# A change to a kernel

A Trainium2 kernel in raw Bass. Each change is traced through the code before it is run; then its result is given, and at the end why.

## The inputs

The reference program's inputs, by name, type and shape:

~~~text
x: float32 [6250, 256]
src: int32 [200000]
dst: int32 [200000]
edge_attr_64: float32 [200000, 64]
edge_weight: float32 [200000]
L0_gnn_weight: float32 [256, 256]
L0_gnn_attn_l: float32 [4, 64]
L0_gnn_attn_r: float32 [4, 64]
L1_gnn_ln_g: float32 [256]
L1_gnn_ln_b: float32 [256]
L1_gnn_Wq: float32 [256, 256]
L1_gnn_bq: float32 [256]
L1_gnn_Wk: float32 [256, 256]
L1_gnn_bk: float32 [256]
L1_gnn_Wv: float32 [256, 256]
L1_gnn_bv: float32 [256]
L1_gnn_Wo: float32 [256, 256]
L1_gnn_bo: float32 [256]
L1_gnn_Wdk: float32 [256, 64]
L1_gnn_bdk: float32 [256]
L1_gnn_Wdv: float32 [256, 64]
L1_gnn_bdv: float32 [256]
~~~

## The kernel

This version passes the check below. Parts that the changes do not touch are left out, as marked.

~~~python
import math
from contextlib import ExitStack
import concourse.bass as bass
from concourse import mybir
P = 128
F32 = mybir.dt.float32
F32R = mybir.dt.float32r
BF16 = mybir.dt.bfloat16
I32 = mybir.dt.int32
U32 = mybir.dt.uint32
ALU = mybir.AluOpType
ACT = mybir.ActivationFunctionType
AX = mybir.AxisListType
EPS = 1e-5
BIASED = 20
SLOPE = 0.01
CUTOFF = 5.0
H = 256
HEADS = 4
DH = H // HEADS
R = 64
LOT = 10
GROUP = 4
SPAN = P * GROUP
BLOCK_TILES = 16
BLOCK = P * BLOCK_TILES
def gnn_kernel(nc, x, x_turned, src_tiles, dst_tiles, edge_weight_tiles, src_first, dst_first, attr_groups, n_edges,
               weight, attn_l, attn_r, ln_g, ln_b, wqkv_t, bqkv, wo_t, bo, wd_t, bd, out):
    N = x.shape[0]
    BLOCKS = src_tiles.shape[1] // BLOCK_TILES
    TILES = -(-N // P)
    NP = (TILES + 1) * P
    FULL, REST = N // P, N % P
    TAB = H + 2 * HEADS
    SPARE_TILES, SPARE_ROWS = divmod(BLOCKS * BLOCK - n_edges, P)
    assert SPARE_TILES <= BLOCKS
    xt_tab = nc.dram_tensor("xt_tab", (TILES * P, TAB), F32, kind="Internal").ap()
    left_tab = nc.dram_tensor("left_tab", (TILES * P, HEADS), F32, kind="Internal").ap()
    q_tab = nc.dram_tensor("q_tab", (NP, 2 * H), F32, kind="Internal").ap()
    kv_tab = nc.dram_tensor("kv_tab", (TILES * P, 2 * H), F32, kind="Internal").ap()
    sum_tab = nc.dram_tensor("sum_tab", (NP, H), F32, kind="Internal").ap()
    with ExitStack() as top:
        def keep(name, shape, dt):
            return top.enter_context(nc.sbuf_tensor(name, shape, dt))
# ... lines 45 to 68 left out
        with nc.cleanup_on_exit(), ExitStack() as ctx:
            def sb(name, shape, dt):
                return ctx.enter_context(nc.sbuf_tensor(name, shape, dt))
            def psum(name, shape, dt):
                return ctx.enter_context(nc.psum_tensor(name, shape, dt))
            def sem(name):
                return nc.alloc_semaphore(name=name)
# ... lines 76 to 78 left out
            SLOTS = 6
# ... lines 80 to 118 left out
            PAIRS = range(0, TILES, 2)
            LOTS = LOT // 2
            stored = [sem(f"stored{j}") for j in range(LOTS)]
            projected, projected_copied = sem("projected"), sem("projected_copied")
            with nc.Block() as block:
                @block.sync
                def _(sp):
                    def load(i):
                        part = pieces[i]
                        first, end = part[0] * P, min((part[-1] + 1) * P, N)
                        sp.dma_start(x_t[:, :, first:end], x_turned[:, first:end].rearrange("(k p) n -> p k n", p=P)).then_inc(landed[i], 16)
# ... lines 130 to 156 left out
                def _(pool):
# ... lines 158 to 182 left out
                    pool.wait_ge(small_landed, 16 * 4)
                    nc.gpsimd.tensor_scalar(bo_half[:], bo_rep[:], half_one[:], no_shift[:], ALU.mult, ALU.add).then_inc(half_ready, 1)
                    pool.wait_ge(half_ready, 1)
                @block.scalar
                def _(act):
                    nc.scalar.preload_act_table(ACT.Sin)
                    def copy_projected(t):
                        act.wait_ge(projected, t + 1)
                        if t >= LOT:
                            act.wait_ge(stored[t % LOT // 2], 32 * (t // LOT))
                        nc.scalar.copy(xt_out[:, t % LOT, :], xt_ps[:, t % SLOTS, 0:TAB]).then_inc(projected_copied, 1)
                    def round_weights():
                        act.wait_ge(wd_landed, 64)
                        nc.scalar.copy(wd_hi_lo[:], wd_raw[:]).then_inc(wd_rounded, 1)
                        nc.scalar.copy(wd_bias[0:R, :], wd_raw[0:R, :]).then_inc(wd_rounded, 1)
                        nc.scalar.copy(wd_bias[R:P, :], bd_raw[R:P, :]).then_inc(wd_rounded, 1)
                    def sine():
                        act.wait_ge(angle_ready, 1)
                        nc.scalar.activation(dist[:], wrapped[:], ACT.Sin, bias=half_pi[:], scale=-math.pi / CUTOFF).then_inc(sine_ready, 1)
# ... lines 202 to 209 left out
                    def bias_products():
                        pe.wait_ge(b_ready, 1)
                        pe.wait_ge(bias_landed, 32)
                        for part, (a, b) in enumerate(((0, 512), (512, 768))):
                            for k in range(2):
                                last = nc.tensor.matmul(bias_ps[part][:, 0:b - a], b_wide[:, k, :], wqkv[:, k, a:b], start=(k == 0), stop=(k == 1))
                            last.then_inc(bias_done, 1)
# ... lines 217 to 230 left out
                def _(dve):
                    count = [0]
                    def then(ins):
                        count[0] += 1
                        ins.then_inc(dve_step, 1)
                        dve.wait_ge(dve_step, count[0])
# ... lines 237 to 265 left out
                    then(nc.vector.tensor_reduce(ends[:, 0, :], by_block, AX.X, ALU.min))
                    nc.vector.tensor_scalar(ends[:, 0, :], ends[:, 0, :], -1.0, None, ALU.mult).then_inc(ends_ready, 1)
                    dve.wait_ge(ends_ready, 2)
                    if SPARE_TILES:
# ... lines 270 to 280 left out
                    then(nc.vector.tensor_scalar(wrapped[:], wrapped[:], -CUTOFF, None, ALU.add))
                    nc.vector.scalar_tensor_tensor(out=wrapped[:], in0=wrapped[:], scalar=-1.0, in1=wrapped[:], op0=ALU.mult, op1=ALU.max).then_inc(angle_ready, 1)
                    dve.wait_ge(bias_done, 2)
                    nc.vector.scalar_tensor_tensor(out=every_row[:, 0:512], in0=bqkv_rep[:, 0:512], scalar=1.0 / H, in1=bias_ps[0][:], op0=ALU.mult, op1=ALU.add)
# ... lines 285 to 306 left out
                    then(nc.vector.tensor_scalar(dist[:], dist[:], -0.5, 0.5, ALU.mult, ALU.add))
                    nc.vector.tensor_tensor(cut[:], cut[:], dist[:], ALU.mult)
        layer0(nc, dict(
            x=x, x_sb=x_sb, ident=ident, wqkv=wqkv, bo_half=bo_half, first_idx=first_idx,
# ... lines 311 to 317 left out
class Scope:
    def __init__(self, nc, ctx, prefix):
        self.nc, self.ctx, self.prefix = nc, ctx, prefix
    def sb(self, name, shape, dt):
        return self.ctx.enter_context(self.nc.sbuf_tensor(self.prefix + name, shape, dt))
    def psum(self, name, shape, dt):
        return self.ctx.enter_context(self.nc.psum_tensor(self.prefix + name, shape, dt))
    def sem(self, name):
        return self.nc.alloc_semaphore(name=self.prefix + name)
    def sems(self, name, n):
        return [self.sem(f"{name}{j}") for j in range(n)]
def layer0(nc, shared):
# ... lines 330 to 332 left out
    C = 5
    HEAD = (2, 3, 3, 4)
    EARLY = len(HEAD)
    LATER, LAST = divmod(TILES - sum(HEAD), C)
    SIZES = HEAD + (C,) * LATER + ((LAST,) if LAST else ())
    CHUNKS = len(SIZES)
    STARTS = [sum(SIZES[:g]) for g in range(CHUNKS)]
    assert sum(SIZES) == TILES
    CHUNK_OF = [g for g in range(CHUNKS) for _ in range(SIZES[g])]
    RING = 2 * C
    DST_RING = 3 * C
    OUT = 6
    SLOTS = 3
    with nc.cleanup_on_exit(), ExitStack() as ctx:
        scope = Scope(nc, ctx, "l0_")
        sb, psum, sem, sems = scope.sb, scope.psum, scope.sem, scope.sems
        by_src = sb("by_src", [P, TILES, HEADS], F32)
        by_dst = sb("by_dst", [P, DST_RING, TAB], F32)
# ... lines 351 to 374 left out
        turned_ps = psum("turned_ps", [P, 2, 512], F32)
        q_ps = psum("q_ps", [P, SLOTS, 512], F32)
        kv_ps = psum("kv_ps", [P, SLOTS, 2 * H], F32)
        src_landed, dst_landed, x_landed = sems("src_landed", CHUNKS), sems("dst_landed", CHUNKS), sems("x_landed", CHUNKS)
        scored, leaked, topped, centred, exped, totalled, inverted, alpha_ready = (
            sem(n) for n in ("scored", "leaked", "topped", "centred", "exped", "totalled", "inverted", "alpha_ready"))
# ... lines 381 to 385 left out
        turned, turned_copied, q_done, kv_done, q_high, q_low, kv_copied = (
            sem(n) for n in ("turned", "turned_copied", "q_done", "kv_done", "q_high", "q_low", "kv_copied"))
        q_stored, kv_stored = sems("q_stored", OUT), sems("kv_stored", OUT)
        ones_ready, biased = sem("ones_ready"), sem("biased")
        def chunk(g):
            return range(STARTS[g], STARTS[g] + SIZES[g]) if 0 <= g < CHUNKS else range(0)
        def rows(t):
            return slice(t * P, (t + 1) * P)
        zeroed = sem("zeroed")
        blank = [range(a, min(a + 2, TILES + 1)) for a in range(0, TILES + 1, 2)]
        def x_loads(g):
            return len({(t + 1) * P <= x.shape[0] for t in chunk(g)})
        with nc.Block() as block:
            @block.gpsimd
            def _(pool):
# ... lines 401 to 409 left out
                for g in range(CHUNKS):
                    for i, t in enumerate(chunk(g)):
                        pool.wait_ge(normed_ready, t + 1)
                        nc.gpsimd.tensor_scalar(x_sb[:, t, :], x_sb[:, t, :], rstd[:, g, 0, i:i + 1], shift[:, g, 0, i:i + 1],
                                                ALU.mult, ALU.add).then_inc(x1_ready, 1)
                        if t >= TILES - BIASED // 2:
                            first = 2 * (t - TILES + BIASED // 2)
                            pool.wait_ge(x1_ready, first + 2)
                            for u in (first, first + 1):
                                nc.gpsimd.tensor_tensor(x_sb[:, u, :], x_sb[:, u, :], bo_half[:], ALU.add).then_inc(biased, 1)
                pool.wait_ge(x1_ready, TILES)
                pool.wait_ge(biased, BIASED)
            @block.sync
            def _(sp):
# ... lines 424 to 431 left out
                for t in range(TILES):
                    sp.wait_ge(kv_copied, t + 1)
                    sp.dma_start(kv_tab[rows(t), :], kv_out[:, t % OUT, :]).then_inc(kv_stored[t % OUT], 16)
                    sp.wait_ge(q_low, t + 1)
                    sp.dma_start(q_tab[rows(t), :], q_out[:, t % OUT, :].bitcast(F32)).then_inc(q_stored[t % OUT], 16)
                    if t + len(blank) >= TILES:
                        part = blank[t + len(blank) - TILES]
# ... lines 439 to 445 left out
            def _(pe):
                def turn_tile(t):
                    pe.wait_ge(normed_ready, t + 1)
                    if t >= 2:
                        pe.wait_ge(turned_copied, t - 1)
                    for k in range(2):
                        last = nc.tensor.transpose(turned_ps[:, t % 2, k * P:(k + 1) * P], normed[:, t % RING, k * P:(k + 1) * P], ident[:])
                    last.then_inc(turned, 1)
                for t in range(TILES):
# ... lines 455 to 462 left out
                    for k in range(2):
                        last = nc.tensor.matmul(q_ps[:, t % SLOTS, 0:H], normed_t[:, t % SLOTS, k * P:(k + 1) * P], wqkv[:, k, 0:H],
                                                start=(k == 0), stop=(k == 1))
                    last.then_inc(q_done, 1)
# ... lines 467 to 473 left out
            def _(act):
                def copy_turned(t):
                    act.wait_ge(turned, t + 1)
                    if t >= SLOTS:
                        act.wait_ge(kv_done, t - SLOTS + 1)
                    nc.scalar.activation(normed_t[:, t % SLOTS, :], turned_ps[:, t % 2, 0:H], ACT.Identity, bias=ones[:]).then_inc(turned_copied, 1)
                def round_q(t):
                    act.wait_ge(q_done, t + 1)
                    if t >= OUT:
                        act.wait_ge(q_stored[t % OUT], 16 * (t // OUT))
                    nc.scalar.copy(q_out[:, t % OUT, 0:H], q_ps[:, t % SLOTS, 0:H]).then_inc(q_high, 1)
                def copy_kv(t):
                    act.wait_ge(kv_done, t + 1)
                    if t >= OUT:
                        act.wait_ge(kv_stored[t % OUT], 16 * (t // OUT))
                    nc.scalar.copy(kv_out[:, t % OUT, :], kv_ps[:, t % SLOTS, :]).then_inc(kv_copied, 1)
                def evacuate(t):
                    if 0 <= t < TILES:
                        copy_turned(t)
                    if 0 <= t - 2 < TILES:
                        round_q(t - 2)
                        copy_kv(t - 2)
                def probabilities(g):
                    act.wait_ge(centred, g + 1)
                    if g >= 2:
                        act.wait_ge(alpha_ready, g - 1)
                    nc.scalar.activation(prob[:, g % 2, 0:SIZES[g], :], score[:, g % 2, 0:SIZES[g], :], ACT.Exp).then_inc(exped, 1)
                def root(g):
                    act.wait_ge(inverse_ready, g + 1)
                    nc.scalar.activation(rstd[:, g, :, 0:SIZES[g]], inverse[:, g, :, 0:SIZES[g]], ACT.Sqrt).then_inc(rstd_ready, 1)
                def second_norm(g, i):
                    t = STARTS[g] + i
                    if i == 0:
                        act.wait_ge(shift_ready, g + 1)
                    if t >= RING:
                        act.wait_ge(turned, t - RING + 1)
                    nc.scalar.activation(normed[:, t % RING, :], x_sb[:, t, :], ACT.Identity,
                                         bias=shift[:, g, 1, i:i + 1], scale=rstd[:, g, 1, i:i + 1]).then_inc(normed_ready, 1)
# ... lines 512 to 536 left out
            def _(dve):
                def low_q(t):
                    if 0 <= t < TILES:
                        dve.wait_ge(q_high, t + 1)
                        if t >= OUT:
                            dve.wait_ge(q_stored[t % OUT], 16 * (t // OUT))
                        nc.vector.tensor_tensor(q_out[:, t % OUT, H:2 * H], q_ps[:, t % SLOTS, 0:H], q_out[:, t % OUT, 0:H], ALU.subtract).then_inc(q_low, 1)
                def queries(tiles):
                    for t in tiles:
                        low_q(t - 3)
                def scores(g):
# ... lines 548 to 553 left out
                    while at < n:
                        t = STARTS[g] + at
                        first = t % DST_RING
                        m = min(n - at, DST_RING - first)
                        last = nc.vector.tensor_tensor(score[:, s, at:at + m, :], by_src[:, t:t + m, :], by_dst[:, first:first + m, H + HEADS:], ALU.add)
                        at += m
                    last.then_inc(scored, 1)
                    dve.wait_ge(scored, g + 1)
                    nc.vector.scalar_tensor_tensor(out=leaky[:, s, 0:n, :], in0=score[:, s, 0:n, :], scalar=SLOPE, in1=score[:, s, 0:n, :],
                                                   op0=ALU.mult, op1=ALU.max).then_inc(leaked, 1)
                def centre(g):
                    s, n = g % 2, SIZES[g]
                    dve.wait_ge(leaked, g + 1)
                    nc.vector.tensor_reduce(top_score[:, s, 0:n], leaky[:, s, 0:n, :], AX.X, ALU.max).then_inc(topped, 1)
                    dve.wait_ge(topped, g + 1)
                    nc.vector.tensor_tensor(score[:, s, 0:n, :], leaky[:, s, 0:n, :], top_score[:, s, 0:n].unsqueeze(2).broadcast_to([P, n, HEADS]),
                                            ALU.subtract).then_inc(centred, 1)
                def alphas(g):
                    s, n = g % 2, SIZES[g]
                    dve.wait_ge(exped, g + 1)
                    nc.vector.tensor_reduce(total[:, s, 0:n], prob[:, s, 0:n, :], AX.X, ALU.add).then_inc(totalled, 1)
                    dve.wait_ge(totalled, g + 1)
                    nc.vector.reciprocal(inverted_total[:, s, 0:n], total[:, s, 0:n]).then_inc(inverted, 1)
                    dve.wait_ge(inverted, g + 1)
                    nc.vector.tensor_tensor(alpha[:, s, 0:n, :], prob[:, s, 0:n, :], inverted_total[:, s, 0:n].unsqueeze(2).broadcast_to([P, n, HEADS]),
                                            ALU.mult).then_inc(alpha_ready, 1)
                def mix(g, meanwhile):
                    n = SIZES[g]
                    for i in range(n + 5):
                        if i < n:
# ... lines 584 to 586 left out
                            nc.vector.tensor_tensor(weighed[:, t % 3, :].rearrange("p (h d) -> p h d", h=HEADS),
                                                    by_dst[:, t % DST_RING, 0:H].rearrange("p (h d) -> p h d", h=HEADS),
                                                    alpha[:, g % 2, i, :].unsqueeze(2).broadcast_to([P, HEADS, DH]), ALU.mult).then_inc(weighed_ready, 1)
                        if 0 <= i - 1 < n:
                            t = STARTS[g] + i - 1
                            dve.wait_ge(weighed_ready, t + 1)
                            nc.vector.tensor_tensor(halved[:, t % 3, :], weighed[:, t % 3, 0:2 * DH], weighed[:, t % 3, 2 * DH:], ALU.add).then_inc(halved_ready, 1)
                        if 0 <= i - 2 < n:
                            t = STARTS[g] + i - 2
                            dve.wait_ge(halved_ready, t + 1)
                            nc.vector.tensor_tensor(mixed[:, t % 3, :], halved[:, t % 3, 0:DH], halved[:, t % 3, DH:], ALU.add).then_inc(mixed_ready, 1)
                        if 0 <= i - 3 < n:
                            t = STARTS[g] + i - 3
# ... lines 600 to 602 left out
                            nc.vector.tensor_tensor(x_sb[:, t, :].rearrange("p (h d) -> p h d", h=HEADS),
                                                    x_sb[:, t, :].rearrange("p (h d) -> p h d", h=HEADS),
                                                    mixed[:, t % 3, :].unsqueeze(1).broadcast_to([P, HEADS, DH]), ALU.add).then_inc(sum_ready, 1)
                        if 0 <= i - 4 < n:
                            t = STARTS[g] + i - 4
# ... lines 608 to 619 left out
                def invert(g):
                    n = SIZES[g]
                    dve.wait_ge(var_ready, g + 1)
                    nc.vector.tensor_scalar(padded_var[:, g, 0:n], mean_var[:, g, 0:n, 1], EPS, None, ALU.add).then_inc(padded, 1)
                    dve.wait_ge(padded, g + 1)
                    nc.vector.reciprocal(inverse[:, g, 0, 0:n], padded_var[:, g, 0:n]).then_inc(first_inverse, 1)
                    dve.wait_ge(first_inverse, g + 1)
                    nc.vector.tensor_tensor(unit_var[:, g, 0:n], mean_var[:, g, 0:n, 1], inverse[:, g, 0, 0:n], ALU.mult).then_inc(unit_ready, 1)
                    dve.wait_ge(unit_ready, g + 1)
                    nc.vector.tensor_scalar(padded_unit[:, g, 0:n], unit_var[:, g, 0:n], EPS, None, ALU.add).then_inc(unit_padded, 1)
                    dve.wait_ge(unit_padded, g + 1)
                    nc.vector.reciprocal(unit_inverse[:, g, 0:n], padded_unit[:, g, 0:n]).then_inc(unit_inverted, 1)
                    dve.wait_ge(unit_inverted, g + 1)
                    nc.vector.tensor_tensor(inverse[:, g, 1, 0:n], inverse[:, g, 0, 0:n], unit_inverse[:, g, 0:n], ALU.mult).then_inc(inverse_ready, 1)
                def shifts(g):
                    n = SIZES[g]
                    dve.wait_ge(rstd_ready, g + 1)
                    nc.vector.scalar_tensor_tensor(out=shift[:, g, :, 0:n], in0=mean_var[:, g, 0:n, 0].unsqueeze(1).broadcast_to([P, 2, n]), scalar=-1.0,
                                                   in1=rstd[:, g, :, 0:n], op0=ALU.mult, op1=ALU.mult).then_inc(shift_ready, 1)
                nc.vector.memset(ones[:], 1.0).then_inc(ones_ready, 1)
                late = []
                for g in range(CHUNKS + 1):
# ... lines 642 to 650 left out
                    if g < CHUNKS:
# ... lines 652 to 654 left out
                        if g < EARLY:
                            scores(g + 1)
                            centre(g + 1)
                    else:
                        queries(leaving[1:3])
                    queries(leaving[3:4])
                queries(late)
                queries(range(TILES, TILES + 3))
class Visits:
    KINDS = {"cur": (3, 1), "prev": (2, 1), "prev2": (1, 1), "now16": (16, 16), "next16": (32, 16), "now32": (32, 32), "late32": (16, 32)}
    def __init__(self, eng, name, kinds):
        self.eng, self.kinds = eng, kinds.split()
        self.cur, self.prev, self.prev2, self.now16, self.next16, self.now32, self.late32 = (
            eng.alloc_register(f"{name}_{x}") if x in self.kinds else None
            for x in ("cur", "prev", "prev2", "now16", "next16", "now32", "late32"))
        for register, kind in self.registers():
            eng.reg_mov(register, self.KINDS[kind][0])
    def registers(self):
        every = {"cur": self.cur, "prev": self.prev, "prev2": self.prev2, "now16": self.now16, "next16": self.next16,
                 "now32": self.now32, "late32": self.late32}
        return [(every[kind], kind) for kind in self.kinds]
    def of(self, c, lag):
        return self.cur if c >= lag else self.prev
    def of_last(self, c, lag):
        assert c >= lag
        return self.prev
    def before(self, c, lag):
        return self.prev if c >= lag else self.prev2
    def step(self):
        for register, kind in self.registers():
            self.eng.reg_add(register, register, self.KINDS[kind][1])
def edge_stage(nc, shared):
    ident_bf, iota, steps, src_tiles, dst_f, cut, window_f, walk, total, wd_hi_lo, wd_bias = (
        shared[n] for n in ("ident_bf", "iota", "steps", "src_tiles", "dst_f", "cut", "window_f", "walk", "total", "wd_hi_lo", "wd_bias"))
    q_tab, kv_tab, sum_tab, attr_groups, NP, N, BLOCKS = (
        shared[n] for n in ("q_tab", "kv_tab", "sum_tab", "attr_groups", "NP", "N", "BLOCKS"))
    high, low, q_win, hot, hot_t, weighed_hot = (shared[n] for n in ("high", "low", "q_win", "hot", "hot_t", "weighed_hot"))
    G = GROUP
    GROUPS = BLOCK_TILES // G
    HALF = BLOCK_TILES // 2
    with nc.cleanup_on_exit(), ExitStack() as ctx:
        scope = Scope(nc, ctx, "e_")
        sb, psum, sem, sems = scope.sb, scope.psum, scope.sem, scope.sems
        attr = sb("attr", [P, GROUPS, SPAN], F32)
        idx = sb("idx", [P, BLOCK_TILES], I32)
        kv = sb("kv", [P, BLOCK_TILES, 2 * H], F32)
        q_next = sb("q_next", [P, 2 * H], F32)
        place = sb("place", [P, BLOCK_TILES], BF16)
        gated = sb("gated", [P, BLOCK_TILES, 2 * H], F32)
        dot = sb("dot", [P, BLOCK_TILES], F32)
        silu_dot = sb("silu_dot", [P, BLOCK_TILES], F32)
        cut_now = sb("cut_now", [P, BLOCK_TILES], F32)
        attn = sb("attn", [P, BLOCK_TILES], F32)
        sums = sb("sums", [P, H], F32)
        prior = sb("prior", [P, H], F32)
        gate_ps = psum("gate_ps", [P, G, 2 * H], F32)
        q_ps = psum("q_ps", [P, G, H], F32)
        hot_ps = psum("hot_ps", [P, 2 * G, P], BF16)
        sum_ps = psum("sum_ps", [P, 2 * H], F32)
        attr_landed, idx_landed, q_landed = sems("attr_landed", GROUPS), sems("idx_landed", 2), sem("q_landed")
        q_ready, idx_free = sem("q_ready"), sems("idx_free", 2)
        kv_landed = [sems(f"kv_landed{i}_", 2) for i in range(GROUPS)]
        stored, prior_landed, all_stored = sem("stored"), sem("prior_landed"), sem("all_stored")
        high_ready, low_ready, hot_ready, turned, hot_t_ready = (
            sems(n, GROUPS) for n in ("high_ready", "low_ready", "hot_ready", "turned", "hot_t_ready"))
        gate_done, silu_ready, q_done, gated_ready, dotted, weighed_ready = (
            [sems(f"{n}{i}_", 2) for i in range(GROUPS)]
            for n in ("gate_done", "silu_ready", "q_done", "gated_ready", "dotted", "weighed_ready"))
        silu_dot_ready, attn_ready, summed = (sems(n, GROUPS) for n in ("silu_dot_ready", "attn_ready", "summed"))
        place_ready, cut_ready, sums_ready = sem("place_ready"), sem("cut_ready"), sem("sums_ready")
        go, row_ready, rest_zero, pool_ready, act_ready, dve_ready = (
            sem(n) for n in ("go", "row_ready", "rest_zero", "pool_ready", "act_ready", "dve_ready"))
        FEW = 2
        first_row = sb("first_row", [FEW, 1], I32)
        def visits(eng, t):
            return eng.value_load(walk[0:1, 0, bass.ds(t, 1)], min_val=1, max_val=-(-N // P))
        def all_visits(eng):
            return eng.value_load(total[0:1, 0:1], min_val=BLOCKS, max_val=BLOCKS * -(-N // P))
        def window_row(eng, first, r):
            return nc.s_assert_within(first + r * P, 0, NP - P,
                                      skip_runtime_bounds_check_because="a window starts at or below the largest dst")
        def slot(c, lag):
            return (c - lag) % GROUPS
        def pair(s, p):
            return slice(s * G + 2 * p, s * G + 2 * p + 2)
        def preset(eng, group, lag):
            for i, s in enumerate(group):
                eng.sem_inc(s, 2 if i + lag < GROUPS else 1)
        with nc.Block() as block:
            @block.sync
            def _(sp):
                visit = Visits(sp, "sp_e", "prev prev2 now16 next16")
                row_before, row_before2 = sp.alloc_register("sp_row_before"), sp.alloc_register("sp_row_before2")
                sp.reg_mov(row_before, 0)
                sp.reg_mov(row_before2, 0)
                def load_attr(c, t):
                    sp.wait_ge(go, 1)
                    sp.wait_ge(low_ready[c], visit.prev)
                    part = attr_groups[bass.ds(t * (GROUPS * R) + c * R, R), :]
                    sp.dma_start(attr[0:R, c, :], part).then_inc(attr_landed[c], 16)
                    sp.dma_start(attr[R:P, c, :], part).then_inc(attr_landed[c], 16)
                def load_idx(half, t):
                    sp.wait_ge(go, 1)
                    sp.wait_ge(idx_free[half], visit.prev)
                    sp.dma_start(idx[:, half * HALF:(half + 1) * HALF],
                                 src_tiles[:, bass.ds(t * BLOCK_TILES + half * HALF, HALF)]).then_inc(idx_landed[half], 16)
                def rows_of(register):
                    row = nc.s_assert_within(sp.snap(register), 0, NP - P,
                                             skip_runtime_bounds_check_because="it is a window's first row")
                    return sum_tab[bass.ds(row, P), :]
                def store_sums(taken, register):
                    sp.wait_ge(go, 1)
                    sp.wait_ge(sums_ready, taken)
                    sp.dma_start(rows_of(register), sums[:]).then_inc(stored, 16)
                def load_prior(register):
                    sp.wait_ge(go, 1)
                    sp.wait_ge(stored, visit.now16)
                    sp.dma_start(prior[:], rows_of(register)).then_inc(prior_landed, 16)
# ... lines 773 to 796 left out
            def _(pool):
# ... lines 798 to 801 left out
                FREED = 3
                AHEAD = 10
                def gather(k):
                    pool.indirect_dma_start(kv[:, k, :], None, kv_tab,
                                            bass.IndirectOffsetOnAxis(ap=idx[:, k:k + 1], axis=0)).then_inc(kv_landed[k // G][k % G // 2], 16)
                def gather_half(half):
                    pool.wait_ge(go, 1)
                    pool.wait_ge(idx_landed[half], visit.now16)
                    for k in range(half * HALF, (half + 1) * HALF):
                        if k % 2 == 0:
                            nearer = (k - AHEAD) % BLOCK_TILES
                            pool.wait_ge(go, 1)
                            pool.wait_ge(gated_ready[nearer // G][nearer % G // 2], visit.of(k, AHEAD))
                            pool.wait_ge(go, 1)
                            pool.wait_ge(gated_ready[k // G][k % G // 2], visit.prev)
                        gather(k)
                        if k == half * HALF + FREED - 1:
                            before = 1 - half
                            for s in (2 * before, 2 * before + 1):
                                for p in range(2):
                                    pool.wait_ge(kv_landed[s][p], visit.now32 if half else visit.late32)
                            pool.sem_inc(idx_free[before], 1)
                nc.gpsimd.memset(first_row[:], 0).then_inc(row_ready, 1)
# ... lines 825 to 836 left out
            def _(pe):
                visit = Visits(pe, "pe_e", "cur prev prev2")
                preset(pe, turned, 0)
                for p in range(2):
                    preset(pe, [s[p] for s in gate_done], 1)
                    preset(pe, [s[p] for s in q_done], 1)
                preset(pe, summed, 4)
                def segment_sum(c, p):
                    pe.wait_ge(weighed_ready[c][p], visit.prev)
                    if c == 0 and p == 0:
                        pe.wait_ge(sums_ready, visit.prev2)
                    for k in (2 * p, 2 * p + 1):
                        last = nc.tensor.matmul(sum_ps[:, 0:H], weighed_hot[:, c % 2, k, :], gated[:, c * G + k, H:2 * H],
                                                start=(c == 0 and k == 0), stop=(c == GROUPS - 1 and k == G - 1))
                    if p == 1:
                        last.then_inc(summed[c], 1)
                def gates(c, p):
                    s = slot(c, 1)
                    if p == 0:
                        pe.wait_ge(low_ready[s], visit.of(c, 1))
                    pe.wait_ge(gated_ready[slot(c, 2)][p], visit.of(c, 2))
                    for k in (2 * p, 2 * p + 1):
                        cols = slice(k * P, (k + 1) * P)
                        nc.tensor.matmul(gate_ps[:, k, :], high[:, s % 2, cols], wd_hi_lo[:], start=True, stop=False)
                        last = nc.tensor.matmul(gate_ps[:, k, :], low[:, s % 2, cols], wd_bias[:], start=False, stop=True)
                    last.then_inc(gate_done[s][p], 1)
                def turn_hot(c):
                    pe.wait_ge(hot_ready[c], visit.cur)
                    pe.wait_ge(hot_t_ready[slot(c, 1)], visit.of(c, 1))
                    for k in range(G):
                        last = nc.tensor.transpose(hot_ps[:, k, :], hot[:, c, :, k], ident_bf[:])
                    last.then_inc(turned[c], 1)
                def gather_q(c, p, of):
                    s = slot(c, 1)
                    if p == 0:
                        pe.wait_ge(hot_t_ready[s], of(c, 1))
                        if s == 0:
                            pe.wait_ge(q_ready, visit.cur)
                    pe.wait_ge(dotted[slot(c, 2)][p], of(c, 2))
                    for k in (2 * p, 2 * p + 1):
                        nc.tensor.matmul(q_ps[:, k, :], hot_t[:, s % 2, k, :], q_win[:, 0:H], start=True, stop=False)
                        last = nc.tensor.matmul(q_ps[:, k, :], hot_t[:, s % 2, k, :], q_win[:, H:2 * H], start=False, stop=True)
                    last.then_inc(q_done[s][p], 1)
                pe.wait_ge(dve_ready, 1)
                pe.wait_ge(act_ready, 1)
                with pe.Fori(0, all_visits(pe)):
                    for c in range(GROUPS):
                        gates(c, 0)
                        gates(c, 1)
                        segment_sum(c, 0)
                        segment_sum(c, 1)
                        turn_hot(c)
                        of = visit.of
                        if c == GROUPS - 1:
                            visit.step()
                            of = visit.of_last
                        gather_q(c, 0, of)
                        gather_q(c, 1, of)
                for c in range(GROUPS):
                    for p in range(2):
                        segment_sum(c, p)
                        if c == 0:
                            gates(c, p)
                            gather_q(c, p, visit.of)
            @block.scalar
            def _(act):
                visit = Visits(act, "act_e", "cur prev prev2 now16 now32")
                preset(act, high_ready, 0)
                preset(act, hot_t_ready, 0)
                preset(act, silu_dot_ready, 3)
                act.sem_inc(q_ready, 2)
                for p in range(2):
                    preset(act, [s[p] for s in silu_ready], 1)
                    preset(act, [s[p] for s in weighed_ready], 3)
                def silu_of_dot(c):
                    s = slot(c, 3)
                    act.wait_ge(dotted[s][1], visit.of(c, 3))
                    nc.scalar.activation(silu_dot[:, s * G:(s + 1) * G], dot[:, s * G:(s + 1) * G], ACT.Silu).then_inc(silu_dot_ready[s], 1)
                def round_attr(c):
                    act.wait_ge(attr_landed[c], visit.now32)
                    act.wait_ge(gate_done[slot(c, 2)][1], visit.of(c, 2))
                    nc.scalar.copy(high[:, c % 2, :], attr[:, c, :]).then_inc(high_ready[c], 1)
                def silu(c, p):
                    s = slot(c, 1)
                    act.wait_ge(gate_done[s][p], visit.of(c, 1))
                    nc.scalar.activation(gate_ps[:, 2 * p:2 * p + 2, :], gate_ps[:, 2 * p:2 * p + 2, :], ACT.Silu).then_inc(silu_ready[s][p], 1)
                def take_window():
                    act.wait_ge(q_landed, visit.now16)
                    act.wait_ge(q_done[GROUPS - 1][1], visit.prev)
                    nc.scalar.copy(q_win[:], q_next[:]).then_inc(q_ready, 1)
                def weigh(c):
                    s = slot(c, 3)
                    act.wait_ge(attn_ready[s], visit.of(c, 3))
                    if c == 0:
                        act.wait_ge(summed[GROUPS - 1], visit.prev2)
                    else:
                        act.wait_ge(summed[c - 1], visit.prev)
                    for k in range(G):
                        last = nc.scalar.activation(weighed_hot[:, s % 2, k, :], hot[:, s, :, k], ACT.Copy, scale=attn[:, s * G + k:s * G + k + 1])
                        if k % 2:
                            last.then_inc(weighed_ready[s][k // 2], 1)
                def copy_hot(c):
                    act.wait_ge(turned[c], visit.cur)
                    act.wait_ge(q_done[slot(c, 2)][1], visit.of(c, 2))
                    nc.scalar.copy(hot_t[:, c % 2, :, :], hot_ps[:, 0:G, :]).then_inc(hot_t_ready[c], 1)
                for k in range(0, G, 2):
                    last = nc.scalar.copy(gate_ps[:, k:k + 2, :], weighed_hot[:].rearrange("p a k n -> p a (k n)"))
                last.then_inc(act_ready, 1)
                nc.scalar.preload_act_table(ACT.Silu)
                act.wait_ge(dve_ready, 1)
                with act.Fori(0, all_visits(act)):
                    for c in range(GROUPS):
                        silu_of_dot(c)
                        if c == 1:
                            take_window()
                        round_attr(c)
                        silu(c, 0)
                        silu(c, 1)
                        weigh(c)
                        copy_hot(c)
                    visit.step()
                for c in range(GROUPS - 1):
                    silu_of_dot(c)
                    if c == 0:
                        silu(c, 0)
                        silu(c, 1)
                    weigh(c)
            @block.vector
            def _(dve):
                nc.vector.memset(kv[:, 3 * G:BLOCK_TILES, :], 0.0).then_inc(rest_zero, 1)
                visit = Visits(dve, "dve_e", "cur prev now16 now32 late32")
                preset(dve, low_ready, 0)
                preset(dve, hot_ready, 0)
                preset(dve, attn_ready, 3)
                for p in range(2):
                    preset(dve, [s[p] for s in gated_ready], 2)
                    preset(dve, [s[p] for s in dotted], 2)
                dve.sem_inc(place_ready, 2)
                dve.sem_inc(cut_ready, 2)
                nc.vector.memset(sums[:], 0.0).then_inc(sums_ready, 1)
                for t in (dot, silu_dot, attn, cut_now):
                    nc.vector.memset(t[:], 0.0)
                for t in (gated[:, 0:2 * G, H:2 * H], q_ps[:]):
                    last = nc.vector.memset(t, 0.0)
                last.then_inc(dve_ready, 1)
                def gate_rows(c, p):
                    s = slot(c, 2)
                    dve.wait_ge(kv_landed[s][p], visit.now32 if c >= 2 else visit.late32)
                    dve.wait_ge(silu_ready[s][p], visit.of(c, 2))
                    nc.vector.tensor_tensor(gated[:, pair(s, p), :], kv[:, pair(s, p), :], gate_ps[:, 2 * p:2 * p + 2, :],
                                            ALU.mult).then_inc(gated_ready[s][p], 1)
                def dot_rows(c, p):
                    s = slot(c, 2)
                    dve.wait_ge(gated_ready[s][p], visit.of(c, 2))
                    dve.wait_ge(q_done[s][p], visit.of(c, 2))
                    for k in (2 * p, 2 * p + 1):
                        rows = gated[:, s * G + k, 0:H]
                        last = nc.vector.tensor_tensor_reduce(rows, rows, q_ps[:, k, :], 1.0, 0.0,
                                                              ALU.mult, ALU.add, dot[:, s * G + k:s * G + k + 1])
                    last.then_inc(dotted[s][p], 1)
                def attend(c):
                    s = slot(c, 3)
                    cols = slice(s * G, (s + 1) * G)
                    if c == 3:
                        dve.wait_ge(cut_ready, visit.cur)
                    dve.wait_ge(silu_dot_ready[s], visit.of(c, 3))
                    nc.vector.tensor_tensor(attn[:, cols], silu_dot[:, cols], cut_now[:, cols], ALU.mult).then_inc(attn_ready[s], 1)
                def one_hot(c):
                    dve.wait_ge(weighed_ready[c][1], visit.prev)
                    if c == 0:
                        dve.wait_ge(place_ready, visit.cur)
                    nc.vector.tensor_tensor(hot[:, c, :, :], iota[:], place[:, c * G:(c + 1) * G].unsqueeze(1).broadcast_to([P, P, G]),
                                            ALU.is_equal).then_inc(hot_ready[c], 1)
                def low_attr(c):
                    dve.wait_ge(high_ready[c], visit.cur)
                    nc.vector.tensor_tensor(low[0:R, c % 2, :], attr[0:R, c, :], high[0:R, c % 2, :], ALU.subtract).then_inc(low_ready[c], 1)
                def take_sums():
                    dve.wait_ge(stored, visit.now16)
                    dve.wait_ge(go, 1)
                    dve.wait_ge(prior_landed, visit.now16)
                    dve.wait_ge(summed[GROUPS - 1], visit.prev)
                    nc.vector.tensor_tensor(sums[:], sum_ps[:, 0:H], prior[:], ALU.add).then_inc(sums_ready, 1)
                dve.wait_ge(dve_ready, 1)
                dve.wait_ge(pool_ready, 1)
                dve.wait_ge(act_ready, 1)
                gate_rows(0, 0)
                with dve.Fori(0, BLOCKS) as t:
                    n = visits(dve, t)
                    with dve.Fori(0, n) as r:
                        for c in range(GROUPS):
                            if c:
                                gate_rows(c, 0)
                            gate_rows(c, 1)
                            if c == 0:
                                dve.wait_ge(hot_ready[GROUPS - 1], visit.prev)
                                nc.vector.tensor_scalar(place[:], dst_f[:, bass.ds(t * BLOCK_TILES, BLOCK_TILES)], window_f[:, bass.ds(t, 1)],
                                                        steps[:, bass.ds(r, 1)], ALU.subtract, ALU.subtract).then_inc(place_ready, 1)
                            if c == 0:
                                dot_rows(c, 0)
                                one_hot(c)
                            else:
                                one_hot(c)
                                dot_rows(c, 0)
# ... lines 1040 to 1042 left out
                            if c == 2:
                                dve.wait_ge(attn_ready[GROUPS - 1], visit.prev)
                                nc.vector.tensor_copy(cut_now[:], cut[:, bass.ds(t * BLOCK_TILES, BLOCK_TILES)]).then_inc(cut_ready, 1)
                            if c == GROUPS - 1:
                                take_sums()
                        visit.step()
                        gate_rows(0, 0)
                for c in range(GROUPS - 1):
                    if c == 1:
                        gate_rows(c, 0)
# ... lines 1053 to 1058 left out
def output_stage(nc, shared):
    x_sb, ident, wo, bo_half, sum_tab, out, N = (
        shared[n] for n in ("x_sb", "ident", "wo", "bo_half", "sum_tab", "out", "N"))
    COUNT = -(-N // P)
    SLOTS = 3
    C = 6
    NORM_LAG = 4
    def cut_up(sizes):
        parts, at = [], 0
        while at < COUNT:
            size = min(sizes[min(len(parts), len(sizes) - 1)], COUNT - at)
            parts.append(range(at, at + size))
            at += size
        return parts
# ... lines 1073 to 1079 left out
    with nc.cleanup_on_exit(), ExitStack() as ctx:
        scope = Scope(nc, ctx, "o_")
        sb, psum, sem, sems = scope.sb, scope.psum, scope.sem, scope.sems
        sums = sb("sums", [P, COUNT, H], F32)
        sums_t = sb("sums_t", [P, SLOTS, 2 * P], F32)
# ... lines 1085 to 1091 left out
        out_ps = psum("out_ps", [P, SLOTS, 512], F32)
        landed, stored = sems("landed", len(pieces)), sem("stored")
        rest_ready = sem("rest_ready")
        turned, turned_copied, done, sum_ready, stat_ready, result_ready = (
# ... lines 1096 to 1098 left out
        def span(part):
            return slice(part[0], part[-1] + 1)
        with nc.Block() as block:
            @block.sync
            def _(sp):
                for i, part in enumerate(pieces):
                    sp.dma_start(sums[:, span(part), :],
                                 sum_tab[part[0] * P:(part[-1] + 1) * P, :].rearrange("(i p) c -> p i c", p=P)).then_inc(landed[i], 16)
                for t in range(COUNT):
                    rows = min(P, N - t * P)
                    sp.wait_ge(result_ready, t + 1)
                    sp.dma_start(out[t * P:t * P + rows, :], sums[0:rows, t, :]).then_inc(stored, 16)
                sp.wait_ge(stored, 16 * COUNT)
            @block.gpsimd
            def _(pool):
                for t in range(BIASED, COUNT):
                    pool.wait_ge(turned, t - BIASED + 1)
                    nc.gpsimd.tensor_tensor(x_sb[:, t, :], x_sb[:, t, :], bo_half[:], ALU.add).then_inc(rest_ready, 1)
            @block.tensor
            def _(pe):
                def turn_tile(t):
                    if t in (part[0] for part in pieces):
                        pe.wait_ge(landed[piece_of[t]], 16)
                    if t >= 2:
                        pe.wait_ge(turned_copied, t - 1)
                    for k in range(2):
                        last = nc.tensor.transpose(turned_ps[:, t % 2, k * P:(k + 1) * P], sums[:, t, k * P:(k + 1) * P], ident[:])
                    last.then_inc(turned, 1)
# ... lines 1127 to 1140 left out
                def copy_turned(t):
                    act.wait_ge(turned, t + 1)
                    if t >= SLOTS:
                        act.wait_ge(done, t - SLOTS + 1)
                    nc.scalar.copy(sums_t[:, t % SLOTS, :], turned_ps[:, t % 2, 0:H]).then_inc(turned_copied, 1)
                def root(g):
                    if g == 0:
                        act.wait_ge(eps_ready, 1)
                    act.wait_ge(var_ready, g + 1)
                    nc.scalar.activation(spread_of[:, span(chunks[g])], mean_var[:, span(chunks[g]), 1], ACT.Sqrt, bias=eps[:]).then_inc(root_ready, 1)
                def norm(g, t):
                    if t == chunks[g][0]:
                        act.wait_ge(shift_ready, g + 1)
                    nc.scalar.activation(sums[:, t, :], x_sb[:, t, :], ACT.Identity, bias=shift[:, t:t + 1],
                                         scale=rstd[:, t:t + 1]).then_inc(result_ready, 1)
# ... lines 1156 to 1168 left out
            def _(dve):
                def add_rest(t):
                    dve.wait_ge(done, t + 1)
                    if t >= BIASED:
                        dve.wait_ge(rest_ready, t - BIASED + 1)
                    nc.vector.scalar_tensor_tensor(out=x_sb[:, t, :], in0=x_sb[:, t, :], scalar=2.0, in1=out_ps[:, t % SLOTS, 0:H],
                                                   op0=ALU.mult, op1=ALU.add).then_inc(sum_ready, 1)
                def spread(t):
                    dve.wait_ge(sum_ready, t + 1)
                    nc.vector.bn_stats(stats[:, t, :], x_sb[:, t, :]).then_inc(stat_ready, 1)
                def gather_stats(g, t):
                    dve.wait_ge(stat_ready, t + 1)
                    last = nc.vector.bn_aggr(mean_var[:, t, :], stats[:, t, :])
                    if t == chunks[g][-1]:
                        last.then_inc(var_ready, 1)
                def shifts(g):
                    cols = span(chunks[g])
                    dve.wait_ge(root_ready, g + 1)
                    nc.vector.reciprocal(rstd[:, cols], spread_of[:, cols]).then_inc(rstd_ready, 1)
                    dve.wait_ge(rstd_ready, g + 1)
                    nc.vector.scalar_tensor_tensor(out=shift[:, cols], in0=mean_var[:, cols, 0], scalar=-1.0, in1=rstd[:, cols],
                                                   op0=ALU.mult, op1=ALU.mult).then_inc(shift_ready, 1)
                nc.vector.memset(eps[:], EPS).then_inc(eps_ready, 1)
                for g, part in enumerate(chunks):
# ... lines 1193 to 1207 left out
def kernel(x, src, dst, edge_attr_64, edge_weight, L0_gnn_weight, L0_gnn_attn_l, L0_gnn_attn_r, L1_gnn_ln_g, L1_gnn_ln_b,
# ... lines 1209 to 1222 left out
    def by_tile(values):
        return np.ascontiguousarray(np.asarray(values)[order].reshape(blocks * BLOCK_TILES, P).T)
    def by_group(values):
        return np.ascontiguousarray(np.asarray(values)[order].reshape(-1, SPAN, R).transpose(0, 2, 1).reshape(-1, SPAN))
    def first_edges(values):
        return np.ascontiguousarray(np.asarray(values)[:tiles * P].reshape(tiles, P).T)
    def columns(values):
        return np.ascontiguousarray(np.asarray(values).reshape(2, P).T)
    def beside(*weights):
        return np.ascontiguousarray(np.concatenate([np.asarray(w).T for w in weights], axis=1))
    def joined(*biases):
        return np.concatenate([np.asarray(b) for b in biases])
# ... lines 1235 to 1245 left out
    args = {n: nc.dram_tensor(f"{n}_dram", v.shape, mybir.dt.from_np(v.dtype), kind="ExternalInput").ap() for n, v in arrays.items()}
    out = nc.dram_tensor("out_dram", x.shape, F32, kind="ExternalOutput").ap()
# ... lines 1248 to 1251 left out
~~~

## The check

Each version is built for the chip and then run in the instruction-level simulator with its race detector on. The run must end, and the outputs must be finite and agree with the reference within bounds. A version can fail by a data race, a semaphore race, a deadlock, NaN or inf, wrong values, a read of memory that it has not written, or a refusal by the build. The simulator fills memory that was never written with NaN and refuses most reads of bytes that still belong to an earlier tile.

## Change 1, to the kernel above

~~~diff
--- before.py
+++ after.py
@@ -705,6 +705,7 @@
         silu_dot = sb("silu_dot", [P, BLOCK_TILES], F32)
         cut_now = sb("cut_now", [P, BLOCK_TILES], F32)
         attn = sb("attn", [P, BLOCK_TILES], F32)
+        products = sb("products", [P, 2, H], F32)
         sums = sb("sums", [P, H], F32)
         prior = sb("prior", [P, H], F32)
         gate_ps = psum("gate_ps", [P, G, 2 * H], F32)
@@ -717,6 +718,7 @@
         stored, prior_landed, all_stored = sem("stored"), sem("prior_landed"), sem("all_stored")
         high_ready, low_ready, hot_ready, turned, hot_t_ready = (
             sems(n, GROUPS) for n in ("high_ready", "low_ready", "hot_ready", "turned", "hot_t_ready"))
+        multiplied = sems("multiplied", GROUPS)
         gate_done, silu_ready, q_done, gated_ready, dotted, weighed_ready = (
             [sems(f"{n}{i}_", 2) for i in range(GROUPS)]
             for n in ("gate_done", "silu_ready", "q_done", "gated_ready", "dotted", "weighed_ready"))
@@ -872,7 +874,7 @@
                         pe.wait_ge(hot_t_ready[s], of(c, 1))
                         if s == 0:
                             pe.wait_ge(q_ready, visit.cur)
-                    pe.wait_ge(dotted[slot(c, 2)][p], of(c, 2))
+                    pe.wait_ge(multiplied[slot(c, 2)] if p else dotted[slot(c, 2)][p], of(c, 2))
                     for k in (2 * p, 2 * p + 1):
                         nc.tensor.matmul(q_ps[:, k, :], hot_t[:, s % 2, k, :], q_win[:, 0:H], start=True, stop=False)
                         last = nc.tensor.matmul(q_ps[:, k, :], hot_t[:, s % 2, k, :], q_win[:, H:2 * H], start=False, stop=True)
@@ -907,9 +909,19 @@
                 act.sem_inc(q_ready, 2)
                 for p in range(2):
                     preset(act, [s[p] for s in silu_ready], 1)
+                preset(act, [s[1] for s in dotted], 3)
+                for p in range(2):
                     preset(act, [s[p] for s in weighed_ready], 3)
+                def add_products(c):
+                    s = slot(c, 3)
+                    act.wait_ge(multiplied[s], visit.of(c, 3))
+                    for k in range(2, G):
+                        last = nc.scalar.activation(products[:, k - 2, :], gated[:, s * G + k, 0:H], ACT.Copy,
+                                                    accum_out=dot[:, s * G + k:s * G + k + 1])
+                    last.then_inc(dotted[s][1], 1)
                 def silu_of_dot(c):
                     s = slot(c, 3)
+                    act.wait_ge(dotted[s][0], visit.of(c, 3))
                     act.wait_ge(dotted[s][1], visit.of(c, 3))
                     nc.scalar.activation(silu_dot[:, s * G:(s + 1) * G], dot[:, s * G:(s + 1) * G], ACT.Silu).then_inc(silu_dot_ready[s], 1)
                 def round_attr(c):
@@ -946,16 +958,18 @@
                 act.wait_ge(dve_ready, 1)
                 with act.Fori(0, all_visits(act)):
                     for c in range(GROUPS):
-                        silu_of_dot(c)
+                        add_products(c)
                         if c == 1:
                             take_window()
                         round_attr(c)
+                        silu_of_dot(c)
                         silu(c, 0)
                         silu(c, 1)
                         weigh(c)
                         copy_hot(c)
                     visit.step()
                 for c in range(GROUPS - 1):
+                    add_products(c)
                     silu_of_dot(c)
                     if c == 0:
                         silu(c, 0)
@@ -970,7 +984,8 @@
                 preset(dve, attn_ready, 3)
                 for p in range(2):
                     preset(dve, [s[p] for s in gated_ready], 2)
-                    preset(dve, [s[p] for s in dotted], 2)
+                preset(dve, [s[0] for s in dotted], 2)
+                preset(dve, multiplied, 2)
                 dve.sem_inc(place_ready, 2)
                 dve.sem_inc(cut_ready, 2)
                 nc.vector.memset(sums[:], 0.0).then_inc(sums_ready, 1)
@@ -989,11 +1004,15 @@
                     s = slot(c, 2)
                     dve.wait_ge(gated_ready[s][p], visit.of(c, 2))
                     dve.wait_ge(q_done[s][p], visit.of(c, 2))
-                    for k in (2 * p, 2 * p + 1):
-                        rows = gated[:, s * G + k, 0:H]
-                        last = nc.vector.tensor_tensor_reduce(rows, rows, q_ps[:, k, :], 1.0, 0.0,
-                                                              ALU.mult, ALU.add, dot[:, s * G + k:s * G + k + 1])
-                    last.then_inc(dotted[s][p], 1)
+                    if p == 0:
+                        for k in range(2):
+                            rows = gated[:, s * G + k, 0:H]
+                            last = nc.vector.tensor_tensor_reduce(rows, rows, q_ps[:, k, :], 1.0, 0.0,
+                                                                  ALU.mult, ALU.add, dot[:, s * G + k:s * G + k + 1])
+                        last.then_inc(dotted[s][0], 1)
+                    else:
+                        rows = gated[:, pair(s, 1), 0:H]
+                        nc.vector.tensor_tensor(rows, rows, q_ps[:, 2:4, :], ALU.mult).then_inc(multiplied[s], 1)
                 def attend(c):
                     s = slot(c, 3)
                     cols = slice(s * G, (s + 1) * G)
~~~

### Trace

1. The hunks, in order.
- `products` [P, 2, H] F32 is added in SBUF, 2 × 256 × 4 = 2048 bytes a partition.
- `multiplied` adds four semaphores.
- `gather_q` on PE waits on `multiplied` in place of `dotted[..][1]` for p = 1 (`q_ps` rows 2:4, the second bank).
- The ACT presets now give `dotted[s][1]` lag 3. New `add_products` reads `gated[:, s*G+k, 0:H]` for k = 2, 3, writes `products` and `dot`, and increments `dotted[s][1]`. `silu_of_dot` also waits on `dotted[s][0]`.
- In the ACT loop `add_products(c)` comes first and `silu_of_dot(c)` moves behind `round_attr`. The tail gains `add_products`.
- DVE presets `dotted[s][0]` and `multiplied` with lag 2.
- `dot_rows(c, 1)` becomes one in-place multiply that increments `multiplied[s]`.

2. Counts. `cur` starts at 3 and `prev` at 2. `preset` gives 2 where i + lag < 4, else 1.
- `multiplied` starts at 2, 2, 1, 1.
- `dotted[s][0]` starts at 2, 2, 1, 1.
- `dotted[s][1]` starts at 2, 1, 1, 1, where it was 2, 2, 1, 1.

3. First visit on ACT, with s = (c − 3) % 4.
- c = 0: s = 1, waits `multiplied[1] >= prev = 2`, which the preset alone meets.
- c = 1: s = 2, waits `multiplied[2] >= 2`. DVE's `dot_rows(0, 1)` raises it from 1 to 2.
- c = 2: s = 3, met by `dot_rows(1, 1)`.
- c = 3: s = 0, waits cur = 3, raised from 2 to 3 by `dot_rows(2, 1)`.

`add_products` then lifts `dotted[1][1]`, `[2][1]` and `[3][1]` from 1 to 2 and `dotted[0][1]` from 2 to 3. These are the values `silu_of_dot` asks for at c = 0, 1, 2, 3. In visit 5 (from 0) cur = 8 and prev = 7; `multiplied[1]` holds 2 + 5 = 7 after visit 4, and c = 0 waits for 7. In the tail each register has stepped once more and c = 0, 1, 2 follow the same pattern. The DVE tail lines that issue the last `dot_rows` are left out. The counts agree.

4. Does PE overwrite `q_ps` rows 2:4 while DVE reads them? `multiplied` has the writer position and lag-2 preset that `dotted[..][1]` had. The increment sits on the multiply that reads `q_ps[:, 2:4, :]`. At c = 0, `gather_q` waits `multiplied[2] >= 2`, which is `dot_rows(0, 1)`. At c = 3, `of_last` returns the stepped `prev` = 3 for slot 1, raised by `dot_rows(3, 1)`. The line `pe.wait_ge(multiplied[slot(c, 2)] if p else ...)` closes it. The multiply has one PSUM input and one SBUF input, both [P, 2, 256] fp32.

5. Who writes the bytes that the first `add_products` reads? At visit 0, c = 0, s = 1, it reads `gated[:, 6, 0:H]` and `gated[:, 7, 0:H]`. `gated` is allocated in this stage by `sb("gated", ...)`. The printed writers of `gated` are:
- the memset `for t in (gated[:, 0:2 * G, H:2 * H], q_ps[:])`, which covers tiles 0 to 7 but only columns H:2H;
- `gate_rows(c, p)` with s = slot(c, 2);
- `dot_rows`, in place on the same slot.

In visit 0, c = 0, 1, 2, 3 write slots 2, 3, 0, 1, so tiles 4 to 7 are first written at c = 3. The `gate_rows(0, 0)` before the loop writes tiles 8 and 9. Before DVE's step c = 3, no printed line has written columns 0:H of tiles 6 and 7.

6. Why did the passing code not need those bytes? Its warm-up `silu_of_dot(0)` read `dot[:, 4:8]`, which `nc.vector.memset(t[:], 0.0)` clears. Its warm-up `segment_sum` reads `gated[:, c*G+k, H:2*H]`, which the memset covers for tiles 0 to 7. DVE read columns 0:H only after `gated_ready` of the same step. The lag-3 read of columns 0:H is new, and the memset was not widened.

7. Can ACT's read fall after the first real write? Follow the chain:
- `gate_rows(3, 1)` waits `silu_ready[1][1] >= cur = 3`; the lag-1 preset is 2.
- The increment comes from ACT's `silu(2, 1)`, where slot(2, 1) = 1.
- The Trainium skill, PSUM — Partial Sum Buffer, states that the ScalarE queue is strict FIFO, and `add_products(0)` stands two steps earlier in that queue.

So `add_products(0)` is taken up before DVE can write tiles 6 and 7. Its completion is also fenced: `silu_of_dot(0)` waits `dotted[1][1] >= 2`, which only its last activation supplies. The read meets unwritten bytes on every schedule. The start of the GpSimd block is left out and is not assumed to write `gated`.

8. What follows from that read? It is the first work instruction of ACT's loop, held only by `dve_ready` and a preset. If the read were let through, NaN or an earlier stage's bytes would be summed into `dot[:, 6:8]`. They would pass through `silu_dot`, `attn` (times `cut_now` = 0, still NaN) and `weighed_hot[:, 1, 2:4, :]`. From there `segment_sum(1, 1)` carries them into `sum_ps`, and `take_sums` into `sums`. That NaN comes after the read itself. `gated` lies in SBUF that earlier stages' tensors may have held, and such a read is refused.

9. Is the ACT read of `gated` ordered against the next visit's `gate_rows` on the same slot? Take slot 0, read by `add_products(3)`. The next `gate_rows(2, 1)` waits `silu_ready[0][1]` from the next visit's `silu(1, 1)`. On ACT that lies behind `silu_of_dot(3)`, whose wait on `dotted[0][1]` is the completion of the read. That wait orders the pair.

10. Neighbours on `products`. Each `add_products` writes rows 0 and 1 and nothing reads them. Two successive calls write the same bytes, and `act.wait_ge(dotted[s][1], ...)` in `silu_of_dot` stands between them. It waits on the last activation's completion, and the k = 2 write precedes that one in the FIFO.

11. `dot` columns 2, 3 of a slot are rewritten by ACT one visit later. The earlier Silu read incremented `silu_dot_ready`, `attend` waited on it, and `weigh` waits `attn_ready[s]` in the same step, so read and rewrite are ordered. Columns 0, 1 are covered for the read by the added wait on `dotted[s][0]`.

12. Deadlock? `add_products(c)` needs DVE's `dot_rows(c−1, 1)`. That needs `silu(c−1, 1)` through `gate_rows`, and PE's `gather_q(c−2, 1)` through `q_done`, both from earlier steps. `silu_of_dot(c)` still precedes `weigh(c)`, which needs `attend(c)`; the call of `attend` is in lines left out. No cycle shows in the printed lines.

13. Legality and space. The Trainium skill, ScalarE: Activation LUTs, states that an ACTIVATE can give an accumulator output and that copy is in every table set. It does not say whether Copy is allowed together with the accumulator. SBUF grows by 2 KiB and the total cannot be formed. Four more semaphores are small against the 256 on the core, of which some are reserved.

14. Weighing. The counts, the PSUM hand-over and the steady-state ordering hold. One fault is certain on every schedule: the first `add_products(0)` reads `gated[:, 6:8, 0:H]`, which no printed line has written, because the memset covers only `H:2 * H`. NaN in `dot` and the sums would come second. A build refusal is possible but not shown by any line. The forecast is a failure by a read of unwritten memory at the first ACT instruction of the edge loop.

Verdict before the run: it reads memory that it has not written, or goes out of bounds (chance of passing: 5 in 100).

### Result

The version read memory that it had not written, or went out of bounds.

~~~text
RuntimeError: Attempt to read data for sbuf tensor e_gated (id: 86) accessed memory that's potentially conflicting with
  - l0_kv_out (line 322, 
~~~

## Trying a fix

Step 5 found this fault: `e_gated` (id 86) is read by the first `add_products(0)`. The message, cut after "line 322, ", gives that line to the older tensor `l0_kv_out`, allocated in `Scope.sb`. Only slot 1's `0:H` columns lack a first write, so the start-up memset has to cover them.

~~~diff
--- before.py
+++ after.py
@@ -992,5 +992,5 @@
                 for t in (dot, silu_dot, attn, cut_now):
                     nc.vector.memset(t[:], 0.0)
-                for t in (gated[:, 0:2 * G, H:2 * H], q_ps[:]):
+                for t in (gated[:, 0:2 * G, :], q_ps[:]):
                     last = nc.vector.memset(t, 0.0)
                 last.then_inc(dve_ready, 1)
~~~

The memset now writes every column of tiles 0 to 7, and ACT waits for `dve_ready` before its loop, so the warm-up read finds zeros and `dot[:, 6:8]` stays zero. No semaphore count and no byte total changes. The remaining risk lies in what the first fault hid: the `Copy` activation with `accum_out`, the reuse of `products`, and left-out tail lines on DVE. The ordering traced for them holds, so a pass is likely. Chance of passing: 85 in 100.

The patched version passed the check.

The pass confirms that zeroing `gated[:, 0:2 * G, :]` before `dve_ready` cures the fault, with no change to the waits; the patched version was not run on a chip. It gives up nothing of the change. One phrase is too narrow: "Only slot 1's `0:H` columns lack a first write". At that read those columns of tiles 0 to 7 are all unwritten; tiles 6 and 7 are the ones read too early.

## Why change 1 failed

The deciding rule is the check's: most reads of bytes that still belong to an earlier tile are refused, and this one was. A wait that a preset alone meets orders the read after no step of the loop; here only the wait on `dve_ready` puts it after DVE's memsets. Before the change, `dot_rows` alone read columns 0:H, behind `gated_ready` of the same step.

On a chip (not run) there is no NaN fill: the stale sums pass through Silu and meet `cut_now` = 0, so they vanish if finite and can turn into NaN otherwise. The message names a tile of key and value rows, but its list is cut off, so harm is unsettled.

The trace in hindsight. Steps 5 and 7 decided it, and both hold. Step 12 has one false index: `gate_rows(c−1, 1)` waits for `silu(c−2, 1)`, not `silu(c−1, 1)`, as the chain in step 7 shows; that is still an earlier step, so its conclusion stands. Step 8 overstates one case: an earlier stage's finite bytes would end at `cut_now` = 0 and not reach `sums`. Steps 3, 4, 7, 11 and 12 rested partly on left-out lines (the DVE tail, the GpSimd start, the calls of `dot_rows(c, 1)` and `attend`). The result settles step 7's doubt: nothing left out had written those bytes. It also settles step 13: the build took Copy with `accum_out`, the 2048 bytes and the four semaphores. The patched version's pass bears out the conclusions of steps 3, 4 and 9 to 12 in the simulator only. Step 8's NaN path was not run.

To carry over. When a stage of a software pipeline gets a longer lag, on the same engine or another, and its first wait is met by a preset alone, list the bytes that the warm-up trip reads and compare them, tile and column range, with the prologue's writes that the read is ordered after.
